# A change to a kernel

A Trainium2 kernel in Tile. Each change is traced through the code before it is run; then its result is given, and at the end why.

## The inputs

From the reference program:

~~~python
kernel_name = 'mk_cond_seq_d1_seqx_r2_a9e13e'
_drawn_inputs = setup_inputs
def setup_inputs(seed: int=0):
    np.random.seed(seed)
    _w = jnp.asarray
    def _rec_inputs():
        import jax
        import jax.numpy as jnp
        _rk = jax.random.key(seed)
        x = 7.22e-05 + 1 * jax.random.normal(jax.random.fold_in(_rk, 1), (2, 2048, 512), jnp.float32)
        _lenS = 2048 - jax.random.randint(jax.random.fold_in(_rk, 7), (2,), 0, max(1, 2048 // 4) + 1, jnp.int32)
        _lenS2 = 2048 - jax.random.randint(jax.random.fold_in(_rk, 8), (2,), 0, max(1, 2048 // 4) + 1, jnp.int32)
        cond_1024 = 0.0061147 + 1.02565 * jax.random.normal(jax.random.fold_in(_rk, 11), (2, 512), jnp.float32)
        return (x, cond_1024)
    x, cond_1024 = _rec_inputs()
    def _L0_cond_setup():
        import jax, jax.numpy as jnp
        import numpy as np
        DIM = 512
        FF_MULT = 2
        EPS = 1e-06
        def _ln(x):
            mu = jnp.mean(x, axis=-1, keepdims=True)
            var = jnp.mean(jnp.square(x - mu), axis=-1, keepdims=True)
            return (x - mu) * jax.lax.rsqrt(var + EPS)
        key = jax.random.key(seed)
        ks = jax.random.split(key, 12)
        b, n, d = (4, 1024, DIM)
        h = FF_MULT * d
        s = lambda fan_in: 1.0 / np.sqrt(fan_in)
        return {'x': jax.random.normal(ks[0], (b, n, d), jnp.float32), 't': jax.random.normal(ks[1], (b, d), jnp.float32), 'ada_w': jax.random.normal(ks[2], (d, 6 * d), jnp.float32) * s(d), 'ada_b': jnp.zeros((6 * d,), jnp.float32), 'ssm_w1': jax.random.normal(ks[3], (d, d), jnp.float32) * s(d), 'ssm_b1': jnp.zeros((d,), jnp.float32), 'ssm_w2': jax.random.normal(ks[4], (d, d), jnp.float32) * s(d), 'ssm_b2': jnp.zeros((d,), jnp.float32), 'ff_w1': jax.random.normal(ks[5], (d, h), jnp.float32) * s(d), 'ff_b1': jnp.zeros((h,), jnp.float32), 'ff_w2': jax.random.normal(ks[6], (h, d), jnp.float32) * s(h), 'ff_b2': jnp.zeros((d,), jnp.float32)}
    _L0_cond_all = _L0_cond_setup()
    _L0_cond_in = {k: v for k, v in _L0_cond_all.items() if k in ('ada_w', 'ada_b', 'ssm_w1', 'ssm_b1', 'ssm_w2', 'ssm_b2', 'ff_w1', 'ff_b1', 'ff_w2', 'ff_b2')}
    del _L0_cond_all
    return {'x': x, 'cond_1024': cond_1024, 'L0_cond_ada_w': _L0_cond_in['ada_w'], 'L0_cond_ada_b': _L0_cond_in['ada_b'], 'L0_cond_ssm_w1': _L0_cond_in['ssm_w1'], 'L0_cond_ssm_b1': _L0_cond_in['ssm_b1'], 'L0_cond_ssm_w2': _L0_cond_in['ssm_w2'], 'L0_cond_ssm_b2': _L0_cond_in['ssm_b2'], 'L0_cond_ff_w1': _L0_cond_in['ff_w1'], 'L0_cond_ff_b1': _L0_cond_in['ff_b1'], 'L0_cond_ff_w2': _L0_cond_in['ff_w2'], 'L0_cond_ff_b2': _L0_cond_in['ff_b2']}
def setup_inputs(seed=0):
    import zlib
    import numpy as np
    out = dict(_drawn_inputs(seed))
    spreads = {'L0_cond_ada_b': (0.0, 0.1),
     'L0_cond_ssm_b1': (0.0, 0.1),
     'L0_cond_ssm_b2': (0.0, 0.1),
     'L0_cond_ff_b1': (0.0, 0.1),
     'L0_cond_ff_b2': (0.0, 0.1)}
    factors = {}
    for name, (base, spread) in spreads.items():
        noise = np.random.default_rng([zlib.crc32(name.encode()), seed]).standard_normal(out[name].shape)
        drawn = base * np.exp(spread * noise) if base else spread * noise
        out[name] = jnp.asarray(drawn.astype(out[name].dtype))
    for name, factor in factors.items():
        out[name] = (out[name] * factor).astype(out[name].dtype)
    return out
~~~

## The kernel

This version passes the check below.

~~~python
from contextlib import ExitStack
import concourse.bass as bass
import concourse.tile as tile
from concourse import mybir
from concourse._compat import with_exitstack
from concourse.masks import make_identity
F32 = mybir.dt.float32
AF = mybir.ActivationFunctionType
ALU = mybir.AluOpType
EPS = 1e-06
@with_exitstack
def kernel_body(
    ctx: ExitStack,
    tc: tile.TileContext,
    x: bass.AP,
    cond: bass.AP,
    ada_w: bass.AP,
    ada_b: bass.AP,
    w1: bass.AP,
    b1: bass.AP,
    w2: bass.AP,
    b2: bass.AP,
    fw1: bass.AP,
    fb1: bass.AP,
    fw2: bass.AP,
    fb2: bass.AP,
    out: bass.AP,
):
    nc = tc.nc
    P = 128
    B, N, D = x.shape
    H = fw1.shape[1]
    KD = D // P
    KH = H // P
    C = 4
    TB = C * P
    HT = TB // 2
    NBLK = B * N // TB
    PER_B = N // TB
    NADA = ada_w.shape[1] // D
    const = ctx.enter_context(tc.tile_pool(name="const", bufs=1))
    big = ctx.enter_context(tc.tile_pool(name="big", bufs=8))
    sums = ctx.enter_context(tc.tile_pool(name="sums", bufs=5))
    work = ctx.enter_context(tc.tile_pool(name="work", bufs=1))
    small = ctx.enter_context(tc.tile_pool(name="small", bufs=3))
    ps_t = ctx.enter_context(tc.tile_pool(name="ps_t", bufs=2, space=bass.MemoryType.PSUM))
    ps_g = ctx.enter_context(tc.tile_pool(name="ps_g", bufs=2, space=bass.MemoryType.PSUM))
    ctx.enter_context(tc.manual_schedule())
    x_blk = x.flatten_outer_dims().rearrange("(i p c) d -> i p c d", p=P, c=C)
    out_blk = out.flatten_outer_dims().rearrange("(i p c) d -> i p c d", p=P, c=C)
    G = 32
    IDLE = 5
    R_COND, R_ADA = 0, B * KD
    R_B1 = R_ADA + NADA * KD
    R_FB1 = R_B1 + KD
    ROWS = R_FB1 + KH
    def big_tile(name):
        return big.tile([P, KD, D], F32, tag="big", name=name)
    xs = {}
    def load_x(i, pieces=1):
        xs[i] = big_tile(f"x_{i}")
        for s in range(pieces):
            c = slice(s * C // pieces, (s + 1) * C // pieces)
            nc.sync.dma_start(out=xs[i][:, c, :], in_=x_blk[i][:, c, :])
    ada = {}
    def load_ada(g):
        ada[g] = big_tile(f"ada_{g}")
        nc.sync.dma_start(
            out=ada[g], in_=ada_w[:, g * D : (g + 1) * D].rearrange("(k p) n -> p k n", p=P)
        )
    def load_w(name, w, t=None):
        if t is None:
            t = const.tile([P, w.shape[0] // P, w.shape[1]], F32, tag=name, name=name)
        nc.sync.dma_start(out=t, in_=w.rearrange("(k p) n -> p k n", p=P))
        return t
    def load_row(t, row):
        nc.sync.dma_start(out=t, in_=row.unsqueeze(0).to_broadcast([P, D]))
        return t
    rows = const.tile([ROWS, P], F32, tag="rows", name="rows")
    nc.scalar.dma_start(out=rows[R_COND:R_ADA, :], in_=cond.rearrange("b (k p) -> (b k) p", p=P))
    nc.scalar.dma_start(out=rows[R_ADA:R_B1, :], in_=ada_b.rearrange("(k p) -> k p", p=P))
    nc.scalar.dma_start(out=rows[R_B1:R_FB1, :], in_=b1.rearrange("(k p) -> k p", p=P))
    nc.scalar.dma_start(out=rows[R_FB1:ROWS, :], in_=fb1.rearrange("(k p) -> k p", p=P))
    ident = const.tile([P, P], F32, tag="ident", name="ident")
    make_identity(nc, ident)
    load_x(0, 2)
    load_ada(0)
    load_ada(1)
    w1_sb = load_w("w1", w1)
    load_ada(2)
    brows = big_tile("brows")
    nc.gpsimd.memset(brows[:, :2, :], 0.0)
    for n, g in enumerate((2, 5)):
        nc.scalar.dma_start(
            out=brows[:B, n, :], in_=ada_b[g * D : (g + 1) * D].unsqueeze(0).to_broadcast([B, D])
        )
    w2_sb = load_w("w2", w2)
    load_x(1)
    b2_bc = work.tile([P, D], F32, tag="gb", name="gb2_0", bufs=2)
    load_row(b2_bc, b2)
    load_ada(3)
    load_ada(4)
    fw1_sb = load_w("fw1", fw1)
    def ada_rows(g, bias):
        pa = ps_g.tile([P, D], F32, tag="x", name=f"pada_{g}")
        for k in range(KD):
            nc.tensor.matmul(
                pa[k * G : (k + 1) * G, :],
                silu[:, k, :],
                ada[g][:, k, :],
                start=True,
                stop=True,
                tile_position=(0, k * G),
            )
        t = work.tile([P, D], F32, tag="tmp", name=f"adarows_{g}", bufs=4)
        nc.vector.tensor_tensor(t, pa, bias, ALU.add)
        return t
    mods = {}
    def modulation(g0, part):
        g = g0 + part
        pa = ps_g.tile([P, D], F32, tag="x", name=f"pada_{g}")
        w = ada[g].rearrange("p k (n m q) -> p k m n q", n=KD, q=G)
        for k in range(KD):
            for m in range(P // G):
                nc.tensor.matmul(
                    pa[m * G : (m + 1) * G, :P],
                    silu[:, k, :],
                    w[:, k, m],
                    start=(k == 0),
                    stop=(k == KD - 1),
                    tile_position=(0, m * G),
                    skip_group_check=True,
                )
        turned = work.tile([P, KD, G], F32, tag="turned", name=f"turned_{g}", bufs=2)
        nc.vector.transpose(turned.rearrange("p n q -> p (n q)"), pa[:, :P])
        m = const.tile([P, KD, B], F32, tag=f"mod_{g0}_{part}", name=f"mod_{g0}_{part}")
        bias = colsT[:, R_ADA + g * KD : R_ADA + (g + 1) * KD]
        nc.vector.tensor_tensor(m, turned[:, :, :B], bias.unsqueeze(2).to_broadcast([P, KD, B]), ALU.add)
        mods[g0, part] = m
    gate = {}
    def gates(g, b, sums_g):
        pg = ps_t.tile([P, D], F32, tag="t", name=f"pgate_{g}_{b}")
        nc.tensor.matmul(pg, pick_bc[:, b, :], sums_g, start=True, stop=True)
        gate[g, b] = pg
        if b:
            gate[g, b] = work.tile([P, D], F32, tag="gate", name=f"gate_{g}_{b}", bufs=2)
            nc.scalar.activation(gate[g, b], pg, AF.Identity)
    def quarters(lo, hi, a, b):
        return {"11": lo[:, :, a], "12": hi[:, :, a], "21": lo[:, :, b], "22": hi[:, :, b]}
    def sums_of_first(q, s, eng):
        return [
            lambda: eng.tensor_tensor(s[1], q["11"], q["21"], ALU.subtract),
            lambda: eng.tensor_tensor(q["21"], q["21"], q["22"], ALU.add),
            lambda: eng.tensor_tensor(s[0], q["21"], q["11"], ALU.subtract),
            lambda: eng.tensor_tensor(s[2], q["12"], s[0], ALU.subtract),
        ]
    def sums_of_second(q, s, eng, last=None):
        last = last or eng
        return [
            lambda: eng.tensor_tensor(s[1], q["22"], q["12"], ALU.subtract),
            lambda: eng.tensor_tensor(q["12"], q["12"], q["11"], ALU.subtract),
            lambda: eng.tensor_tensor(s[0], q["22"], q["12"], ALU.subtract),
            lambda: last.tensor_tensor(s[2], q["21"], s[0], ALU.subtract),
        ]
    def first_operands(q, s):
        return {"P1": q["11"], "P2": q["12"], "P3": s[2], "P4": q["22"], "P5": q["21"], "P6": s[0], "P7": s[1]}
    def second_operands(q, s):
        return {"P1": q["11"], "P2": q["21"], "P3": q["22"], "P4": s[2], "P5": q["12"], "P6": s[0], "P7": s[1]}
    def thirds(t):
        return [t[:, j] for j in range(3)]
    def weight_of_first(name, w_sb):
        K, M = w_sb.shape[1], w_sb.shape[2]
        s = thirds(const.tile([P, 3, K // 2, M // 2], F32, tag=f"{name}_s", name=f"{name}_s"))
        lo, hi = w_sb[:, : K // 2, :], w_sb[:, K // 2 :, :]
        q = quarters(lo, hi, slice(0, M // 2), slice(M // 2, M))
        return first_operands(q, s), sums_of_first(q, s, nc.gpsimd)
    w2_s, fw2_s = [
        const.tile([P, 3, w.shape[0] // P // 2, D // 2], F32, tag=f"{n}_s", name=f"{n}_s")
        for n, w in (("w2", w2), ("fw2", fw2))
    ]
    def weight_of_second(w_sb, s, gt, engs):
        K = w_sb.shape[1]
        def fold(k):
            engs[k % len(engs)].tensor_tensor(w_sb[:, k, :], w_sb[:, k, :], gt, ALU.mult)
        ops = [lambda k=k: fold(k) for k in range(K)]
        lo, hi = w_sb[:, : K // 2, :], w_sb[:, K // 2 :, :]
        q = {
            "11": lo[:, :, : D // 2],
            "12": lo[:, :, D // 2 :],
            "21": hi[:, :, : D // 2],
            "22": hi[:, :, D // 2 :],
        }
        s = thirds(s)
        return second_operands(q, s), ops + sums_of_second(q, s, nc.gpsimd)
    Q = P // C
    ORDER = ("P1", "P2", "P6", "P5", "P7", "P3", "P4")
    BANK = {"P1": "y", "P6": "y", "P7": "y", "P4": "y", "P2": "x", "P5": "v", "P3": "v"}
    def group(name, kdim, lhs, rhs, after, hooks, parted=(), order=ORDER):
        ps = {}
        for p in order:
            b = BANK[p]
            fresh = b not in ps
            apart = p in parted
            if fresh:
                ps[b] = [
                    ps_g.tile([P, 2, HT], F32, tag=b, name=f"p{b}_{name}_{n}") for n in range(1 + apart)
                ]
            for j in range(2):
                for k in range(kdim):
                    nc.tensor.matmul(
                        ps[b][j * apart][:, j, :],
                        lhs(p, j, k),
                        rhs(p, j, k),
                        start=(fresh and j * (not apart) == 0 and k == 0),
                        stop=(p in ("P2", "P3", "P4") and k == kdim - 1),
                        skip_group_check=True,
                    )
                if apart:
                    after(p, {b: ps[b][j]}, slice(j, j + 1))
            if not apart:
                after(p, {b: ps[b][0]}, slice(0, 2))
            for op in hooks.get(p, ()):
                op()
    def hook(hooks, places, ops):
        for n, op in enumerate(ops):
            hooks.setdefault(places[min(n, len(places) - 1)], []).append(op)
    def tmp(name):
        return work.tile([P, 2, HT], F32, tag="tmp", name=name, bufs=4)
    class Norm:
        def __init__(self, i, which):
            self.i, self.which, self.name = i, which, f"{which}_{i}"
            self.xn = {}
        def stats(self):
            n = self.name
            self.mv = small.tile([P, C, nc.vector.BN_AGGR_DIM], F32, tag="mv", name=f"mv{n}")
            def op(c):
                st = small.tile([P, nc.vector.BN_STATS_DIM], F32, tag="st", name=f"st{n}_{c}")
                nc.vector.bn_stats(st, xs[self.i][:, c, :])
                nc.vector.bn_aggr(self.mv[:, c, :], st)
            return [lambda c=c: op(c) for c in range(C)]
        def scales(self, on_dve=False):
            n, v = self.name, nc.gpsimd
            ve = small.tile([P, C], F32, tag="ve", name=f"ve{n}")
            v.tensor_scalar(ve, self.mv[:, :, 1], EPS, None, ALU.add)
            r = small.tile([P, C], F32, tag="r", name=f"r{n}")
            v.tensor_tensor(r, ve, minus_half, ALU.pow)
            e = small.tile([P, C], F32, tag="e", name=f"e{n}")
            self.rstd = small.tile([P, C], F32, tag="rstd", name=f"rstd{n}")
            self.nmr = small.tile([P, C], F32, tag="nmr", name=f"nmr{n}")
            if on_dve:
                v = nc.vector
                v.tensor_tensor(e, r, ve, ALU.mult)
                v.scalar_tensor_tensor(e, e, -0.5, r, ALU.mult, ALU.mult)
                v.scalar_tensor_tensor(self.rstd, e, 1.5, r, ALU.add, ALU.mult)
                v.scalar_tensor_tensor(self.nmr, self.mv[:, :, 0], -1.0, self.rstd, ALU.mult, ALU.mult)
                return
            v.tensor_tensor(e, r, r, ALU.mult)
            v.tensor_tensor(e, e, ve, ALU.mult)
            v.tensor_scalar(e, e, -0.5, 1.5, ALU.mult, ALU.add)
            v.tensor_tensor(self.rstd, r, e, ALU.mult)
            v.tensor_tensor(self.nmr, self.mv[:, :, 0], self.rstd, ALU.mult)
            v.tensor_scalar(self.nmr, self.nmr, -1.0, None, ALU.mult)
        def blocks(self):
            return work.tile([P, C, KD, C, Q], F32, tag="blocks", name=f"blocks{self.name}")
        def normal(self, c, eng=None, on_pe=False):
            if c == 0:
                self.nT = big_tile(f"nT{self.name}")
                self.xn = self.blocks().rearrange("p m k c q -> p m (k c q)") if on_pe else self.nT
            t = self.xn[:, c, :]
            x_c = xs[self.i][:, c, :]
            if eng is None:
                nc.scalar.activation(
                    t, x_c, AF.Identity, bias=self.nmr[:, c : c + 1], scale=self.rstd[:, c : c + 1]
                )
            else:
                eng.tensor_scalar(
                    t, x_c, self.rstd[:, c : c + 1], self.nmr[:, c : c + 1], ALU.mult, ALU.add
                )
        def turn(self, c):
            if c == 0:
                self.bl = self.blocks()
            nc.vector.transpose(
                self.bl[:, :, :, c, :].rearrange("p m k q -> p k m q"),
                self.nT[:, c, :].rearrange("p (k m q) -> p k m q", k=KD, m=C),
            )
        def move(self):
            for a in range(C):
                for m in range(C):
                    nc.sync.dma_start(
                        out=self.nT[m * Q : (m + 1) * Q, a, :],
                        in_=self.bl[a * Q : (a + 1) * Q, m].rearrange("p k c q -> p (k c q)"),
                    )
        def transpose(self, k, pt=None):
            if pt is None:
                pt = ps_t.tile([P, TB], F32, tag="t", name=f"pt{self.name}_{k}")
            for c in range(C):
                nc.tensor.transpose(
                    pt[:, c * P : (c + 1) * P], self.xn[:, c, k * P : (k + 1) * P], ident
                )
            return pt
        def modulate(self, k, pt=None, eng=None):
            b = self.i // PER_B
            g0 = 0 if self.which == 1 else 3
            shift, scale = [mods[g0, part][:, k, b : b + 1] for part in range(2)]
            dst = self.nT.rearrange("p a (k c q) -> p a k c q", k=KD, c=C)[:, :, k]
            src = dst if pt is None else pt.rearrange("p (c a q) -> p a c q", c=C, a=C)
            if pt is None:
                dst = src = self.nT[:, :, k * P : (k + 1) * P]
            if eng is None:
                nc.scalar.activation(dst, src, AF.Identity, bias=shift, scale=scale)
            else:
                eng.tensor_scalar(dst, src, scale, shift, ALU.mult, ALU.add)
        def turned(self, on_dve=()):
            return [
                lambda k=k: self.modulate(k, self.transpose(k), nc.vector if k in on_dve else None)
                for k in range(KD)
            ]
        def moved(self):
            return [lambda k=k: self.modulate(k) for k in range(KD)]
        def summed(self, eng, last=None):
            s = thirds(sums.tile([P, 3, C, KD // 2, HT // C], F32, tag="s", name=f"nS{self.name}"))
            h = self.nT.rearrange("p a (k h r) -> p a k h r", k=KD, h=2)
            lo, hi = h[:, :, : KD // 2], h[:, :, KD // 2 :]
            q = {
                "11": lo[:, :, :, 0],
                "12": lo[:, :, :, 1],
                "21": hi[:, :, :, 0],
                "22": hi[:, :, :, 1],
            }
            self.ops = second_operands(q, s)
            return sums_of_second(q, s, eng, last)
    def hidden(name, rhs, wops, bT, func, lo, hi, g, hooks, order=ORDER):
        m0 = 2 * g
        half = bT.shape[1] // 2
        tmps = {}
        def bias(r):
            cols = bT[:, r * half + m0 : r * half + m0 + 2]
            return cols.unsqueeze(2).to_broadcast([P, 2, HT])
        def act(dst, src, col):
            nc.scalar.activation(dst[:, m0 : m0 + 2, col * HT : (col + 1) * HT], src, func)
        def after(p, ps, _):
            if p == "P1":
                tmps["s1"] = tmp(f"s1{name}")
                nc.vector.tensor_tensor(tmps["s1"], ps["y"], bias(0), ALU.add)
            elif p == "P2":
                nc.vector.tensor_tensor(tmps["s1"], ps["x"], tmps["s1"], ALU.add)
                act(lo, tmps["s1"], 0)
            elif p == "P6":
                tmps["u2"] = tmp(f"u2{name}")
                nc.vector.tensor_tensor(tmps["u2"], ps["y"], bias(0), ALU.add)
            elif p == "P5":
                tmps["s5"] = tmp(f"s5{name}")
                nc.vector.tensor_tensor(tmps["s5"], ps["v"], bias(1), ALU.add)
            elif p == "P7":
                nc.vector.tensor_tensor(tmps["s5"], ps["y"], tmps["s5"], ALU.add)
                act(hi, tmps["s5"], 1)
            elif p == "P3":
                nc.vector.tensor_tensor(tmps["u2"], ps["v"], tmps["u2"], ALU.add)
                act(lo, tmps["u2"], 1)
            else:
                for j in range(2):
                    nc.scalar.activation(
                        hi[:, m0 + j, :HT], ps["y"][:, j, :], func, bias=bT[:, half + m0 + j : half + m0 + j + 1]
                    )
        group(
            name,
            KD // 2,
            lambda p, j, k: wops[p][:, k, (m0 + j) * P : (m0 + j + 1) * P],
            lambda p, j, k: rhs[p][:, :, k, :].rearrange("p a (c q) -> p c a q", q=Q),
            after,
            hooks,
            order=order,
        )
    def residual(name, i, hops, wops, kdim, hooks, last=False, order=ORDER):
        xt = xs[i]
        F = D // 2
        q = {
            "11": xt[:, 0:2, :F],
            "12": xt[:, 0:2, F:],
            "21": xt[:, 2:4, :F],
            "22": xt[:, 2:4, F:],
        }
        dest = {"P1": "11", "P2": "11", "P6": "12", "P5": "22", "P7": "22", "P3": "12", "P4": "21"}
        def after(p, ps, js):
            d = q[dest[p]][:, js]
            nc.vector.tensor_tensor(d, ps[BANK[p]][:, js], d, ALU.add)
            if last and p in ("P7", "P4"):
                s = slice(2 + js.start, 2 + js.stop)
                f = slice(F, D) if p == "P7" else slice(0, F)
                nc.sync.dma_start(out=out_blk[i][:, s, f], in_=xt[:, s, f])
        parted = ("P1", "P6", "P7", "P4") if last else ()
        group(name, kdim, hops, lambda p, j, k: wops[p][:, k, :], after, hooks, parted, order)
    def biases(i, gb):
        return [
            lambda c=c: nc.gpsimd.tensor_tensor(xs[i][:, c, :], xs[i][:, c, :], gb, ALU.add)
            for c in range(C)
        ]
    def gate_bias(gt, row, name):
        t = work.tile([P, D], F32, tag="gb", name=name, bufs=2)
        load_row(t, row)
        nc.gpsimd.tensor_tensor(t, gt, t, ALU.mult)
        return t
    def store(i, half):
        s = slice(half * C // 2, (half + 1) * C // 2)
        nc.sync.dma_start(out=out_blk[i][:, s, :], in_=xs[i][:, s, :])
    class First:
        def __init__(self, i, rhs, hooks, order=ORDER):
            hA = big_tile(f"hA_{i}")
            self.i, self.lo, self.hi = i, hA[:, : KD // 2, :], hA[:, KD // 2 :, :]
            hidden(f"hA_{i}", rhs, w1_ops, b1T, AF.Gelu, self.lo, self.hi, 0, hooks, order)
        def summed(self, eng):
            s = thirds(sums.tile([P, 3, KD // 2, HT], F32, tag="s", name=f"hSA_{self.i}"))
            q = quarters(self.lo, self.hi, slice(0, HT), slice(HT, TB))
            self.ops = first_operands(q, s)
            return sums_of_first(q, s, eng)
        def __call__(self, p, j, k):
            return self.ops[p][:, k, j * P : (j + 1) * P]
    class Second:
        def __init__(self, i):
            self.i, self.lo, self.hi = i, big_tile(f"hClo_{i}"), big_tile(f"hChi_{i}")
            self.parts = {}
        def group(self, g, rhs, hooks):
            hidden(f"hC_{self.i}_{g}", rhs, fw1_ops, fb1T, AF.Gelu_apprx_tanh, self.lo, self.hi, g, hooks)
        def summed(self, g, eng):
            s = thirds(sums.tile([P, 3, 2, HT], F32, tag="s", name=f"hSC_{self.i}_{g}"))
            r = slice(2 * g, 2 * g + 2)
            q = quarters(self.lo[:, r, :], self.hi[:, r, :], slice(0, HT), slice(HT, TB))
            self.parts[g] = first_operands(q, s)
            return sums_of_first(q, s, eng)
        def __call__(self, p, j, k):
            return self.parts[k // 2][p][:, k % 2, j * P : (j + 1) * P]
    def run(ops):
        for op in ops:
            op()
    EARLY, ALL = ("P1", "P2", "P6", "P5", "P7"), ORDER
    FIRST = ("P1", "P2", "P5", "P6", "P7", "P3", "P4")
    n1 = {0: Norm(0, 1), 1: Norm(1, 1)}
    minus_half = const.tile([P, C], F32, tag="minus_half", name="minus_half")
    nc.gpsimd.memset(minus_half, -0.5)
    silu = const.tile([P, KD, G], F32, tag="silu", name="silu")
    nc.gpsimd.memset(silu, 0.0)
    unread = small.tile([P, C], F32, tag="unread", name="unread", bufs=1)
    nc.scalar.activation(unread, minus_half, AF.Silu)
    colsT = const.tile([P, ROWS], F32, tag="colsT", name="colsT")
    pt = ps_t.tile([P, 512], F32, tag="t", name="rowsT")
    b1T = colsT[:, R_B1:R_FB1]
    fb1T = colsT[:, R_FB1:ROWS]
    idle = ps_g.tile([P, C, P], F32, tag="v", name="idle")
    for n in range(IDLE):
        if n == IDLE - 1:
            nc.tensor.transpose(pt[:, :ROWS], rows, ident[:ROWS, :ROWS])
        nc.tensor.matmul(
            idle, ident, ident.unsqueeze(1).to_broadcast([P, C, P]), start=True, stop=True
        )
    run(n1[0].stats())
    nc.vector.tensor_copy(colsT, pt[:, :ROWS])
    nc.scalar.activation(
        silu[:, :, :B].rearrange("p k b -> p b k"),
        colsT[:, R_COND:R_ADA].rearrange("p (b k) -> p b k", b=B),
        AF.Silu,
    )
    for g in (1, 4):
        rows_g = colsT[:, R_ADA + g * KD : R_ADA + (g + 1) * KD]
        nc.vector.tensor_scalar(rows_g, rows_g, 1.0, None, ALU.add)
    pick = const.tile([P, B], F32, tag="pick", name="pick")
    nc.vector.tensor_reduce(
        pick,
        ident.rearrange("p (k q) -> p q k", q=G)[:, :B, :],
        axis=mybir.AxisListType.X,
        op=ALU.add,
    )
    pick_bc = const.tile([P, B, P], F32, tag="pick_bc", name="pick_bc")
    nc.vector.tensor_copy(pick_bc, pick.unsqueeze(2).to_broadcast([P, B, P]))
    n1[0].scales(on_dve=True)
    w1_ops, w1_sums = weight_of_first("w1", w1_sb)
    run(w1_sums)
    modulation(0, 0)
    for c in range(C):
        n1[0].normal(c, nc.vector if c % 2 else None, on_pe=True)
    modulation(0, 1)
    pts = {}
    def transposed(k):
        pts[k] = n1[0].transpose(k, ps_g.tile([P, TB], F32, tag="yv"[k % 2], name=f"pt1_0_{k}"))
    for k in range(KD):
        transposed(k)
    for k in range(KD):
        n1[0].modulate(k, pts[k], nc.vector if k % 2 else None)
    n1_sums = n1[0].summed(nc.vector)
    run(n1_sums[:2])
    load_ada(5)
    fw2_sb = load_w("fw2", fw2)
    gb, hA = {2: b2_bc}, {}
    found = {}
    def ssm_gate():
        gates(2, 0, found["rows"])
        found["w2"] = weight_of_second(w2_sb, w2_s, gate[2, 0], (nc.vector,))
        nc.vector.tensor_tensor(b2_bc, gate[2, 0], b2_bc, ALU.mult)
    def fold2(lo, hi):
        return [lambda k=k: found["w2"][1][k]() for k in range(lo, hi)]
    hooks = {}
    hook(hooks, ("P1",), n1_sums[2:3])
    hook(hooks, ("P2",), [lambda: found.update(rows=ada_rows(2, brows[:, 0, :]))] + n1_sums[3:])
    st = n1[1].stats()
    hook(hooks, ("P5",), [ssm_gate] + biases(0, b2_bc) + fold2(0, 2))
    hook(hooks, ("P6",), [lambda: gates(2, 1, found["rows"])] + fold2(2, 7))
    hook(hooks, ("P7",), st[:2])
    hook(hooks, ("P3",), st[2:])
    hA[0] = First(0, n1[0].ops, hooks, FIRST)
    w2_ops = found["w2"][0]
    hA_sums = hA[0].summed(nc.vector)
    hooks = {}
    hook(hooks, ("P1",), [n1[1].scales] + fold2(7, 8) + hA_sums[:2])
    hook(hooks, ("P2",), hA_sums[2:] + [lambda: modulation(3, 0)])
    hook(hooks, ("P2",), [lambda c=c: n1[1].normal(c, on_pe=True) for c in range(C)])
    hook(hooks, ("P6",), [lambda: modulation(3, 1)])
    hook(hooks, ("P7", "P3", "P4"), n1[1].turned())
    n2 = {0: Norm(0, 2)}
    st = n2[0].stats()
    hook(hooks, ("P3",), st[:2])
    residual("oA_0", 0, hA[0], w2_ops, KD // 2, hooks, order=FIRST)
    fw1_ops, fw1_sums = weight_of_first("fw1", fw1_sb)
    run(fw1_sums)
    run(n1[1].summed(nc.vector))
    hooks = {}
    hook(hooks, ("P1",), st[2:] + [n2[0].scales])
    hook(hooks, ("P2",), [lambda c=c: n2[0].normal(c, on_pe=True) for c in range(C)])
    hook(hooks, ("P2",), biases(1, gb[2]))
    hook(hooks, ("P6",), [lambda: found.update(rows=ada_rows(5, brows[:, 1, :]))])
    hook(hooks, ("P3", "P3", "P4", "P4"), n2[0].turned((1, 3)))
    hA[1] = First(1, n1[1].ops, hooks, FIRST)
    def ff_gate():
        for b in reversed(range(B)):
            gates(5, b, found["rows"])
        found["fw2"] = weight_of_second(fw2_sb, fw2_s, gate[5, 0], (nc.vector,))
    n2_sums = n2[0].summed(nc.vector, nc.gpsimd)
    run(n2_sums[:2])
    fb2_bc = work.tile([P, D], F32, tag="gb", name="gb5_0", bufs=2)
    load_row(fb2_bc, fb2)
    load_x(2)
    gb[5] = fb2_bc
    def fold5(lo, hi):
        return [lambda k=k: found["fw2"][1][k]() for k in range(lo, hi)]
    def gb5_0():
        nc.vector.tensor_tensor(fb2_bc, gate[5, 0], fb2_bc, ALU.mult)
    first_hooks = {}
    hook(first_hooks, ("P1",), [ff_gate])
    hook(first_hooks, ("P1", "P2"), n2_sums[2:])
    hook(first_hooks, ("P6", "P5", "P7", "P3"), fold5(0, 4))
    fold = None
    for i in range(NBLK):
        nxt, nx2, last = i + 1 < NBLK, i + 2 < NBLK, i + 1 == NBLK
        if nx2:
            n1[i + 2] = Norm(i + 2, 1)
        hooks = {} if i else first_hooks
        if nxt:
            hook(hooks, EARLY if i else ("P2",), hA[i + 1].summed(nc.gpsimd))
        if nx2:
            hook(hooks, ("P2", "P3", "P4"), n1[i + 2].stats())
        if fold:
            hook(hooks, ("P5", "P7"), fold[:2])
        hC = Second(i)
        hC.group(0, n2[i].ops, hooks)
        def second_group(hooks):
            if nx2:
                hook(hooks, ("P1",), [n1[i + 2].scales])
                hook(hooks, EARLY, [lambda c=c: n1[i + 2].normal(c) for c in range(C)])
                hook(hooks, ("P7", "P3", "P3", "P4"), [lambda c=c: n1[i + 2].turn(c) for c in range(C)])
                hook(hooks, ("P4",), [n1[i + 2].move])
            if i == 0:
                hook(hooks, ("P1", "P2", "P6", "P5"), fold5(4, 8))
                hook(hooks, ("P7",), fold5(8, 12) + [gb5_0] + biases(0, gb[5]))
            if fold:
                hook(hooks, EARLY, fold[2:6])
            hC.group(1, n2[i].ops, hooks)
        def ssm_residual(hooks):
            if nx2:
                hook(hooks, ("P7",), n1[i + 2].moved())
            if fold:
                hook(hooks, EARLY, fold[6:8])
                hook(hooks, ("P7",), fold[8:])
            n2[i + 1] = Norm(i + 1, 2)
            hook(hooks, ("P3", "P4"), n2[i + 1].stats())
            residual(f"oA_{i + 1}", i + 1, hA[i + 1], w2_ops, KD // 2, hooks)
        def norm_2(hooks, turns, then):
            hook(hooks, ("P1",), [n2[i + 1].scales] + [lambda c=c: n2[i + 1].normal(c) for c in range(C)])
            hook(hooks, turns, [lambda c=c: n2[i + 1].turn(c) for c in range(C)])
            hook(hooks, (then,), [n2[i + 1].move])
        early = nxt and not nx2
        hooks = {}
        hook(hooks, EARLY, hC.summed(0, nc.gpsimd))
        if early:
            ssm_residual(hooks)
            hooks = {}
            norm_2(hooks, ("P6", "P6", "P5", "P7"), "P7")
        second_group(hooks)
        if i == 0:
            fw2_ops = found["fw2"][0]
        hooks = {}
        hook(hooks, ("P1", "P1", "P1", "P2") if early else EARLY, hC.summed(1, nc.gpsimd))
        if nx2:
            ssm_residual(hooks)
            hooks = {}
        elif not nxt:
            for p in EARLY:
                run(hooks.get(p, ()))
            hooks = {}
        fold = None
        if nx2:
            norm_2(hooks, ("P2", "P2", "P6"), "P6")
        if i + 3 < NBLK:
            hook(hooks, ("P6",), [lambda: load_x(i + 3)])
        refold2 = (i + 2) % PER_B == 0 and nx2
        if refold2:
            hook(hooks, ("P1",), [lambda: load_w("w2", w2, w2_sb)])
        if nx2:
            if refold2:
                gb[2] = gate_bias(gate[2, (i + 2) // PER_B], b2, "gb2_1")
            hook(hooks, ("P1", "P2"), n1[i + 2].summed(nc.gpsimd))
            hook(hooks, ("P2", "P6"), biases(i + 2, gb[2]))
        if nxt:
            hook(hooks, ("P5" if early else "P3",), n2[i + 1].moved())
        hook(hooks, ("P3",), [lambda: store(i, 0)])
        residual(f"oC_{i}", i, hC, fw2_ops, KH // 2, hooks, last)
        if not last:
            store(i, 1)
        if nxt:
            run(n2[i + 1].summed(nc.vector if early else nc.gpsimd))
        refold5 = (i + 1) % PER_B == 0 and nxt
        if refold5:
            load_w("fw2", fw2, fw2_sb)
            gb[5] = gate_bias(gate[5, (i + 1) // PER_B], fb2, "gb5_1")
            fw2_ops, fold = weight_of_second(
                fw2_sb, fw2_s, gate[5, (i + 1) // PER_B], (nc.vector,)
            )
        hooks = {}
        if nxt:
            hook(hooks, EARLY, biases(i + 1, gb[5]))
        if refold2:
            w2_ops, w2_fold = weight_of_second(w2_sb, w2_s, gate[2, (i + 2) // PER_B], (nc.gpsimd,))
            hook(hooks, ALL, w2_fold)
        if nx2:
            hA[i + 2] = First(i + 2, n1[i + 2].ops, hooks)
        else:
            for p in ORDER:
                run(hooks.get(p, ()))
_INS = [
    "x",
    "cond_1024",
    "L0_cond_ada_w",
    "L0_cond_ada_b",
    "L0_cond_ssm_w1",
    "L0_cond_ssm_b1",
    "L0_cond_ssm_w2",
    "L0_cond_ssm_b2",
    "L0_cond_ff_w1",
    "L0_cond_ff_b1",
    "L0_cond_ff_w2",
    "L0_cond_ff_b2",
]
_OUTS = [((2, 2048, 512), "float32")]
def kernel(**inputs):
    import numpy as _np
    import concourse.bacc as _bacc
    import concourse.tile as _tile
    from concourse import mybir as _mybir
    from concourse.bass_utils import run_bass_kernel_spmd as _run
    nc = _bacc.Bacc("TRN2", target_bir_lowering=False, num_devices=1)
    arrays, args = {}, []
    for name in _INS:
        a = _np.ascontiguousarray(inputs[name])
        arrays[f"in_{name}_dram"] = a
        args.append(
            nc.dram_tensor(
                f"in_{name}_dram", a.shape, _mybir.dt.from_np(a.dtype), kind="ExternalInput"
            ).ap()
        )
    for i, (shape, dtype) in enumerate(_OUTS):
        dt = _mybir.dt.from_np(_np.dtype(dtype))
        args.append(nc.dram_tensor(f"out_{i}_dram", shape, dt, kind="ExternalOutput").ap())
    with _tile.TileContext(nc) as tc:
        kernel_body(tc, *args)
    r = _run(nc, [arrays], core_ids=[0])
    got = tuple(r.results[0][f"out_{i}_dram"] for i in range(len(_OUTS)))
    return got[0]
~~~

## The check

Each version is built for the chip and then run in the instruction-level simulator with its race detector on. The run must end, and the outputs must be finite and agree with the reference within bounds. A version can fail by a data race, a semaphore race, a deadlock, NaN or inf, wrong values, a read of memory that it has not written, or a refusal by the build. The simulator fills memory that was never written with NaN and refuses most reads of bytes that still belong to an earlier tile. Tile gives a tile its slot at its first write; tiles of one tag take their slots in the order in which the code first writes them, while other ready work may be reordered; a deadlock over slots is found when the kernel is built. The race detector takes semaphore waits and drains, with what follows from them, as order. Queue order serves between TensorE's matmuls and transposes, except in the row-tile case below; on another engine it does not order a compute instruction's write after an earlier compute instruction's read, whatever the distance. It also counts as data races, when nothing orders them, two engines on one PSUM bank and 32-partition quadrant, reads included; two matmuls from different row tiles of one tiling mode into one bank and quadrant; and two Pool instructions in which different Q7 cores both read or both write the same 16 partitions, the cores being counted from each operand's start partition. A wait on an engine's compute instruction covers its earlier compute instructions. Most reads of SBUF or PSUM bytes last written under another tensor's name are refused, padding included.

## Change 1, to the kernel above

~~~diff
--- before.py
+++ after.py
@@ -89,35 +89,24 @@
     w1_sb = load_w("w1", w1)
     load_ada(2)
     brows = big_tile("brows")
-    nc.gpsimd.memset(brows[:, :2, :], 0.0)
+    nc.gpsimd.memset(brows[:, 0, :], 0.0)
+    rows_bias = {}
     for n, g in enumerate((2, 5)):
-        nc.scalar.dma_start(
-            out=brows[:B, n, :], in_=ada_b[g * D : (g + 1) * D].unsqueeze(0).to_broadcast([B, D])
-        )
+        rows_bias[g] = brows[:, 0, n * P : (n + 1) * P]
+        parts = ada_b[g * D : (g + 1) * D].rearrange("(k m q) -> m k q", k=KD, q=G)
+        for m in range(P // G):
+            nc.scalar.dma_start(
+                out=rows_bias[g][m * G : m * G + B, :].rearrange("b (k q) -> b k q", k=KD),
+                in_=parts[m].unsqueeze(0).to_broadcast([B, KD, G]),
+            )
     w2_sb = load_w("w2", w2)
-    load_x(1)
     b2_bc = work.tile([P, D], F32, tag="gb", name="gb2_0", bufs=2)
     load_row(b2_bc, b2)
+    load_x(1)
     load_ada(3)
     load_ada(4)
     fw1_sb = load_w("fw1", fw1)
-    def ada_rows(g, bias):
-        pa = ps_g.tile([P, D], F32, tag="x", name=f"pada_{g}")
-        for k in range(KD):
-            nc.tensor.matmul(
-                pa[k * G : (k + 1) * G, :],
-                silu[:, k, :],
-                ada[g][:, k, :],
-                start=True,
-                stop=True,
-                tile_position=(0, k * G),
-            )
-        t = work.tile([P, D], F32, tag="tmp", name=f"adarows_{g}", bufs=4)
-        nc.vector.tensor_tensor(t, pa, bias, ALU.add)
-        return t
-    mods = {}
-    def modulation(g0, part):
-        g = g0 + part
+    def ada_rows(g):
         pa = ps_g.tile([P, D], F32, tag="x", name=f"pada_{g}")
         w = ada[g].rearrange("p k (n m q) -> p k m n q", n=KD, q=G)
         for k in range(KD):
@@ -131,20 +120,37 @@
                     tile_position=(0, m * G),
                     skip_group_check=True,
                 )
+        return pa[:, :P]
+    mods = {}
+    def modulation(g0, part):
+        g = g0 + part
+        rows_g = ada_rows(g)
         turned = work.tile([P, KD, G], F32, tag="turned", name=f"turned_{g}", bufs=2)
-        nc.vector.transpose(turned.rearrange("p n q -> p (n q)"), pa[:, :P])
+        nc.vector.transpose(turned.rearrange("p n q -> p (n q)"), rows_g)
         m = const.tile([P, KD, B], F32, tag=f"mod_{g0}_{part}", name=f"mod_{g0}_{part}")
         bias = colsT[:, R_ADA + g * KD : R_ADA + (g + 1) * KD]
         nc.vector.tensor_tensor(m, turned[:, :, :B], bias.unsqueeze(2).to_broadcast([P, KD, B]), ALU.add)
         mods[g0, part] = m
-    gate = {}
-    def gates(g, b, sums_g):
+    gate, gate_rows = {}, {}
+    def rows_of_gates(g):
+        r = const.tile([P, P], F32, tag=f"grows_{g}", name=f"grows_{g}")
+        nc.vector.tensor_tensor(r, ada_rows(g), rows_bias[g], ALU.add)
+        gate_rows[g] = r
+    def make_gate(g, b):
         pg = ps_t.tile([P, D], F32, tag="t", name=f"pgate_{g}_{b}")
-        nc.tensor.matmul(pg, pick_bc[:, b, :], sums_g, start=True, stop=True)
+        parts = pg.rearrange("p (n m q) -> p m n q", n=KD, q=G)
+        for m in range(P // G):
+            s = slice(m * G, (m + 1) * G)
+            nc.tensor.matmul(
+                parts[:, m],
+                pick[s, b, :],
+                gate_rows[g][s, :],
+                start=True,
+                stop=True,
+                tile_position=(m * G, 0),
+                skip_group_check=True,
+            )
         gate[g, b] = pg
-        if b:
-            gate[g, b] = work.tile([P, D], F32, tag="gate", name=f"gate_{g}_{b}", bufs=2)
-            nc.scalar.activation(gate[g, b], pg, AF.Identity)
     def quarters(lo, hi, a, b):
         return {"11": lo[:, :, a], "12": hi[:, :, a], "21": lo[:, :, b], "22": hi[:, :, b]}
     def sums_of_first(q, s, eng):
@@ -395,11 +401,9 @@
             lambda c=c: nc.gpsimd.tensor_tensor(xs[i][:, c, :], xs[i][:, c, :], gb, ALU.add)
             for c in range(C)
         ]
-    def gate_bias(gt, row, name):
-        t = work.tile([P, D], F32, tag="gb", name=name, bufs=2)
-        load_row(t, row)
-        nc.gpsimd.tensor_tensor(t, gt, t, ALU.mult)
-        return t
+    def gate_bias(g, b, row, name):
+        t = load_row(work.tile([P, D], F32, tag="gb", name=name, bufs=2), row)
+        return t, lambda: nc.vector.tensor_tensor(t, gate[g, b], t, ALU.mult)
     def store(i, half):
         s = slice(half * C // 2, (half + 1) * C // 2)
         nc.sync.dma_start(out=out_blk[i][:, s, :], in_=xs[i][:, s, :])
@@ -462,15 +466,14 @@
     for g in (1, 4):
         rows_g = colsT[:, R_ADA + g * KD : R_ADA + (g + 1) * KD]
         nc.vector.tensor_scalar(rows_g, rows_g, 1.0, None, ALU.add)
-    pick = const.tile([P, B], F32, tag="pick", name="pick")
+    pick = const.tile([P, B, P], F32, tag="pick", name="pick")
     nc.vector.tensor_reduce(
-        pick,
+        pick[:, :, 0],
         ident.rearrange("p (k q) -> p q k", q=G)[:, :B, :],
         axis=mybir.AxisListType.X,
         op=ALU.add,
     )
-    pick_bc = const.tile([P, B, P], F32, tag="pick_bc", name="pick_bc")
-    nc.vector.tensor_copy(pick_bc, pick.unsqueeze(2).to_broadcast([P, B, P]))
+    nc.vector.tensor_copy(pick[:, :, 1:], pick[:, :, 0:1].to_broadcast([P, B, P - 1]))
     n1[0].scales(on_dve=True)
     w1_ops, w1_sums = weight_of_first("w1", w1_sb)
     run(w1_sums)
@@ -492,17 +495,18 @@
     gb, hA = {2: b2_bc}, {}
     found = {}
     def ssm_gate():
-        gates(2, 0, found["rows"])
+        make_gate(2, 0)
         found["w2"] = weight_of_second(w2_sb, w2_s, gate[2, 0], (nc.vector,))
+    def gb2_0():
         nc.vector.tensor_tensor(b2_bc, gate[2, 0], b2_bc, ALU.mult)
     def fold2(lo, hi):
         return [lambda k=k: found["w2"][1][k]() for k in range(lo, hi)]
     hooks = {}
     hook(hooks, ("P1",), n1_sums[2:3])
-    hook(hooks, ("P2",), [lambda: found.update(rows=ada_rows(2, brows[:, 0, :]))] + n1_sums[3:])
+    hook(hooks, ("P2",), [lambda: rows_of_gates(2)] + n1_sums[3:])
     st = n1[1].stats()
-    hook(hooks, ("P5",), [ssm_gate] + biases(0, b2_bc) + fold2(0, 2))
-    hook(hooks, ("P6",), [lambda: gates(2, 1, found["rows"])] + fold2(2, 7))
+    hook(hooks, ("P5",), [ssm_gate] + fold2(0, 2))
+    hook(hooks, ("P6",), [gb2_0] + biases(0, b2_bc) + fold2(2, 7))
     hook(hooks, ("P7",), st[:2])
     hook(hooks, ("P3",), st[2:])
     hA[0] = First(0, n1[0].ops, hooks, FIRST)
@@ -525,12 +529,11 @@
     hook(hooks, ("P1",), st[2:] + [n2[0].scales])
     hook(hooks, ("P2",), [lambda c=c: n2[0].normal(c, on_pe=True) for c in range(C)])
     hook(hooks, ("P2",), biases(1, gb[2]))
-    hook(hooks, ("P6",), [lambda: found.update(rows=ada_rows(5, brows[:, 1, :]))])
+    hook(hooks, ("P6",), [lambda: rows_of_gates(5)])
     hook(hooks, ("P3", "P3", "P4", "P4"), n2[0].turned((1, 3)))
     hA[1] = First(1, n1[1].ops, hooks, FIRST)
     def ff_gate():
-        for b in reversed(range(B)):
-            gates(5, b, found["rows"])
+        make_gate(5, 0)
         found["fw2"] = weight_of_second(fw2_sb, fw2_s, gate[5, 0], (nc.vector,))
     n2_sums = n2[0].summed(nc.vector, nc.gpsimd)
     run(n2_sums[:2])
@@ -579,13 +582,17 @@
                 hook(hooks, EARLY, fold[6:8])
                 hook(hooks, ("P7",), fold[8:])
             n2[i + 1] = Norm(i + 1, 2)
-            hook(hooks, ("P3", "P4"), n2[i + 1].stats())
+            st = n2[i + 1].stats()
+            hook(hooks, ("P3", "P4"), st[:2] if early else st)
+            late_stats.extend(st[2:] if early else ())
             residual(f"oA_{i + 1}", i + 1, hA[i + 1], w2_ops, KD // 2, hooks)
         def norm_2(hooks, turns, then):
-            hook(hooks, ("P1",), [n2[i + 1].scales] + [lambda c=c: n2[i + 1].normal(c) for c in range(C)])
+            hook(hooks, ("P1",), late_stats + [n2[i + 1].scales])
+            hook(hooks, ("P1",), [lambda c=c: n2[i + 1].normal(c) for c in range(C)])
             hook(hooks, turns, [lambda c=c: n2[i + 1].turn(c) for c in range(C)])
             hook(hooks, (then,), [n2[i + 1].move])
         early = nxt and not nx2
+        late_stats = []
         hooks = {}
         hook(hooks, EARLY, hC.summed(0, nc.gpsimd))
         if early:
@@ -614,29 +621,34 @@
             hook(hooks, ("P1",), [lambda: load_w("w2", w2, w2_sb)])
         if nx2:
             if refold2:
-                gb[2] = gate_bias(gate[2, (i + 2) // PER_B], b2, "gb2_1")
+                b = (i + 2) // PER_B
+                gb[2], multiply = gate_bias(2, b, b2, f"gb2_{b}")
+                hook(hooks, ("P1",), [lambda: make_gate(2, b), multiply])
             hook(hooks, ("P1", "P2"), n1[i + 2].summed(nc.gpsimd))
             hook(hooks, ("P2", "P6"), biases(i + 2, gb[2]))
         if nxt:
             hook(hooks, ("P5" if early else "P3",), n2[i + 1].moved())
+        if early:
+            hook(hooks, ("P7", "P7", "P3", "P3"), n2[i + 1].summed(nc.vector))
         hook(hooks, ("P3",), [lambda: store(i, 0)])
         residual(f"oC_{i}", i, hC, fw2_ops, KH // 2, hooks, last)
         if not last:
             store(i, 1)
-        if nxt:
-            run(n2[i + 1].summed(nc.vector if early else nc.gpsimd))
+        if nx2:
+            run(n2[i + 1].summed(nc.gpsimd))
         refold5 = (i + 1) % PER_B == 0 and nxt
         if refold5:
             load_w("fw2", fw2, fw2_sb)
-            gb[5] = gate_bias(gate[5, (i + 1) // PER_B], fb2, "gb5_1")
-            fw2_ops, fold = weight_of_second(
-                fw2_sb, fw2_s, gate[5, (i + 1) // PER_B], (nc.vector,)
-            )
+            b = (i + 1) // PER_B
+            make_gate(5, b)
+            gb[5], multiply = gate_bias(5, b, fb2, f"gb5_{b}")
+            multiply()
+            fw2_ops, fold = weight_of_second(fw2_sb, fw2_s, gate[5, b], (nc.vector,))
         hooks = {}
         if nxt:
             hook(hooks, EARLY, biases(i + 1, gb[5]))
         if refold2:
-            w2_ops, w2_fold = weight_of_second(w2_sb, w2_s, gate[2, (i + 2) // PER_B], (nc.gpsimd,))
+            w2_ops, w2_fold = weight_of_second(w2_sb, w2_s, gate[2, b], (nc.vector,))
             hook(hooks, ALL, w2_fold)
         if nx2:
             hA[i + 2] = First(i + 2, n1[i + 2].ops, hooks)
~~~

### Trace

1. Hunks, in order. Here P=128, D=512, KD=4, G=32, B=2, NBLK=8, PER_B=4.
- a. `brows`: the memset covers `[:, 0, :]`. Eight ACT-queue DMAs fill `rows_bias[2]` (columns 0:128) and `rows_bias[5]` (128:256). `load_x(1)` moves after `load_row`.
- b. The old `ada_rows` goes. The matmul loop of `modulation` becomes `ada_rows(g)`, on tag "x" of `ps_g`.
- c. New `rows_of_gates` (const tiles `grows_2`, `grows_5`) and `make_gate` (four matmuls into one `ps_t` tile, tag "t"). The SBUF copy under tag "gate" is removed.
- d. `gate_bias` multiplies on VectorE, deferred.
- e. `pick` becomes [128, 2, 128]; `pick_bc` goes.
- f. First-block hooks: `gb2_0` and `biases(0, …)` move to P6; `rows_of_gates(2)`, `rows_of_gates(5)`, `make_gate(5, 0)`.
- g. `late_stats` and `n2[i + 1].summed` are re-hooked for the `early` trip.
- h. Refolds: `make_gate(2, b)` at i=2 and `make_gate(5, b)` at i=3; the w2 fold moves to VectorE.

2. Hunk a. `parts[m]` is [k, q] with ada_b index k·128 + m·32 + q. The destination is partitions m·32 and m·32+1 (0-1, 32-33, 64-65, 96-97), with 128 columns as (k q). Does `rows_of_gates` read unwritten bytes? It reads all 128 partitions of `brows[:, 0, 0:256]`, and `nc.gpsimd.memset(brows[:, 0, :], 0.0)` covers columns 0:512 under the same name. Nothing now reads `brows[:, 1, :]`. Closed.

3. Hunk b. `w[:, k, m]` is [128, n=4, q=32]. The output `pa[m*32:(m+1)*32, :128]` at partition m·32+b, column n·32+q, is the sum over k for feature n·128+m·32+q. This matches the bias layout of step 2, with n in the place of k. Each m is its own quadrant with its own `start=(k == 0)`, so no group clears the bits of another. All 32 columns of `silu[:, k, :]` are written (memset, then Silu), so every partition of `pa[:, :P]` is written, with zeros for b ≥ 2. The row position is 0 throughout, so these are column tiles. `grows_g` is written whole by one `tensor_tensor` with a single PSUM input.

4. Hunk e. The reduce over k of `ident[p, k·32+q]` for q<2 gives 1 where p mod 32 = b, and lands in `pick[:, :, 0]`. The copy reads column 0 and writes columns 1:128, disjoint elements, and Tile tracks the read after the write. `pick[s, b, :]` is then a [32, 128] operand with row b all ones. Every byte has a writer before `make_gate(2, 0)`.

5. Hunk c, values. For m: lhsT is `pick[32m:32m+32, b, :]` (K=32, M=128) and rhs is `gate_rows[g][32m:32m+32, :]` (N=128). The output at partition p, (n, q), is `grows[32m+b, n·32+q]`, written at column n·128+m·32+q of `pg`. That is the gate for that feature, broadcast over partitions. Each matmul has `start=True, stop=True`, which clears bits over the bank and not data. Nothing accumulates, so the four column sets coexist. The tile position row 32m equals the start partition of both operands, and column 0 equals the output's start. As arithmetic this is right.

6. Hunk c, banks. `pg = ps_t.tile([P, D], F32, …)` is 512 × 4 = 2048 bytes per partition, exactly one bank. The loop by hand:
- m=0: `tile_position=(0, 0)`, columns 0:32, 128:160, 256:288, 384:416, partitions 0-127.
- m=1: `(32, 0)`, columns 32:64, 160:192, and so on, partitions 0-127.
- m=2: `(64, 0)`. m=3: `(96, 0)`, columns 96:128 up to 480:512.

All four have the same shape, K=32 by M=128, so they are one tiling mode with four row tiles. All write the same bank in all four quadrants.

Does anything order m=0 before m=1? The check accepts queue order between TensorE's matmuls and transposes except across row tiles of one tiling mode in one bank and quadrant. The Trainium skill, "PSUM — Partial Sum Buffer", states that different row tiles cannot access one bank at once, that software must synchronise them, and that such writes raised the collision error at four or more fp32 columns. Disjoint columns do not help, since the unit is bank × quadrant. The Trainium skill, "TensorE: Matmul & The Clock Gate", states that matmuls in distinct row groups start a few nanoseconds apart and run concurrently.

Tile gives two TensorE instructions on one tile queue order only. The four matmuls are traced back to back with no drain and no other engine between them. The waits m=1 could carry are on `pick` and `grows_2`, both VectorE writes that precede m=0 and do not follow from it. The removed form was a single K=128 matmul, `nc.tensor.matmul(pg, pick_bc[:, b, :], sums_g, …)`, with no such pair.

Finding: m=0 and m=1 are an unordered pair on one bank and quadrant. It is first met in `ssm_gate` → `make_gate(2, 0)` at hook P5 of `hA_0`, and again in the three later calls.

7. Hunks d, f, h: slots of tag "t" (bufs=2), since a deadlock would be found at build, ahead of the race.
- `pgate_2_0` has its last readers at P6 of `hA_0` (`gb2_0`, and fold ops 2 and 3; ops 4-7 are SBUF sums). The next "t" tiles come at P7 of `oA_0`.
- `pgate_5_0` is written at P1 of `hC_0_0` and read until `gb5_0` at P7 of the second group. The loop uses `turn`/`move`/`moved`, which take no "t" tile.
- `pgate_2_1` is written at P1 of `oC_2` and last read by the w2 folds in `hA_4`.
- `pgate_5_1` is written after `oC_3` and read by `fold` during i=4.

At most two are live, and each release precedes the later demand. No cycle here.

8. Engines on the gates. All readers of `gate[g, b]` are now VectorE: `multiply`, `gb2_0`, `gb5_0`, and `fold` with `(nc.vector,)`. The GpSimd ops in `sums_of_second` and `biases` touch SBUF only. Each VectorE op has one PSUM input. Legal.

9. The closure on `b`. At i=2, `b = 1` is set before `oC_2` runs the lambda. `refold5` is (2+1) % 4 = 3, false, so `gate[2, b]` is `gate[2, 1]`. At i=3, b=1 for gate 5. In hook P1, `multiply` is appended before `biases(4, gb[2])` at P2 and P6. In `hA_0`, `gb2_0` precedes `biases(0, b2_bc)` in the P6 list. Tag "gb" (bufs=2): `gb2_1` takes the slot of `gb2_0`, last read by `biases(3, …)` at i=1. The indices hold.

10. Hunk g, i=6. `st[:2]` covers c=0 at P3 and c=1 at P4, whose rows 0:2 are final after P3 ("11", "12"). `st[2:]` runs at P1 of the next group, before `scales`, after P4 finished "21". `summed` is hooked at P7 and P3 of `oC_6`, after `moved()` at P5. Tag "s" (bufs=5) then holds `hSC_6_0`, `hSC_6_1` and `nS2_7`, with `nS2_6` and `hSA_7` already finished. For i<6 `nx2` still runs the sums, and i=7 needs none.

11. Space. Added per partition: two `grows` at 512 bytes. Removed: two "gate" slots at 2048 bytes. SBUF shrinks, and the PSUM tags are unchanged at 2 + 6 = 8 banks. `brows`, `ada_2` and `ada_5` are last read at the same hooks as before, so "big" lifetimes stand.

12. Weighing. Steps 2-5 and 7-11 close: no unwritten read, slot cycle or illegal operand appears in the printed lines, and the values are right. Step 6 leaves four row-tile matmuls into the one bank of `pgate_2_0` with only queue order between them, on every schedule. The forecast is a data race reported between the m=0 and m=1 matmuls of `make_gate(2, 0)`.

Verdict before the run: it fails with a data race (chance of passing: 7 in 100).

### Result

The version failed with a data race.

~~~text
PsumBankConflict: PSUM bank conflict (core 0): PE WRITE(pgate_2_0_297) and the earlier PE WRITE(pgate_2_0_297) both use PSUM bank 1, partitions 0-31, and nothing orders them: the earlier instruction is PE instruction #83 and engine PE is only synchronized with PE instructions through #78. PSUM collision: two Tensor Engine matmuls from different row tiles (stationary operands at SBUF partitions 0 and 32, tiling mode 32x128) write the same PSUM bank quadrant (partitions 0-127 and 0-127) without ordering. The PE array runs different row tiles of one tiling mode concurrently; on trn2 this is NRT error 1004 (PSUM_COLLISION) at 4 or more fp32 columns per matmul and silently wrong sums at 1-2 columns.
Prior Instruction I-298 :  PE Matmult wait:S[DVE_49]>=31 out=[dt.float32@pgate_2_0_297_set:[[512, 128], [128, 4], [1, 32]]] in=[dt.float32@grows_2_270_set:[[128, 32], [1, 128]], dt.float32@pick_155_set:[[256, 32], [1, 128]]] start_tensor_calc=True stop_tensor_calc=True tile_size=(32, 128) tile_position=(0, 0) 
Current Instruction I-299 :  PE Matmult out=[dt.float32@pgate_2_0_297_set+32:[[512, 128], [128, 4], [1, 32]]] in=[dt.float32@grows_2_270_set+4096:[[128, 32], [1, 128]], dt.float32@pick_155_set+8192:[[256, 32], [1, 128]]] start_tensor_calc=True stop_tensor_calc=True tile_size=(32, 128) tile_position=(32, 0) 
~~~

## Trying a fix

Step 6 found this fault. I-298 is m=0 and I-299 is m=1 of `make_gate(2, 0)`, stationary partitions 0 and 32, mode 32x128, both in bank 1 of `pgate_2_0`. PE is synchronized only through #78, before #83. A repair needs one row tile, so K=128 with a mask per m.

~~~diff
--- before.py
+++ after.py
@@ -141,12 +141,10 @@
         parts = pg.rearrange("p (n m q) -> p m n q", n=KD, q=G)
         for m in range(P // G):
-            s = slice(m * G, (m + 1) * G)
             nc.tensor.matmul(
                 parts[:, m],
-                pick[s, b, :],
-                gate_rows[g][s, :],
-                start=True,
+                pick[:, m, b, :],
+                gate_rows[g],
+                start=(m == 0),
                 stop=True,
-                tile_position=(m * G, 0),
                 skip_group_check=True,
             )
@@ -467,12 +465,9 @@
         rows_g = colsT[:, R_ADA + g * KD : R_ADA + (g + 1) * KD]
         nc.vector.tensor_scalar(rows_g, rows_g, 1.0, None, ALU.add)
-    pick = const.tile([P, B, P], F32, tag="pick", name="pick")
-    nc.vector.tensor_reduce(
-        pick[:, :, 0],
-        ident.rearrange("p (k q) -> p q k", q=G)[:, :B, :],
-        axis=mybir.AxisListType.X,
-        op=ALU.add,
+    pick = const.tile([P, P // G, B, P], F32, tag="pick", name="pick")
+    nc.vector.tensor_copy(
+        pick,
+        ident.rearrange("p (m q) -> p m q", q=G)[:, :, :B].unsqueeze(3).to_broadcast([P, P // G, B, P]),
     )
-    nc.vector.tensor_copy(pick[:, :, 1:], pick[:, :, 0:1].to_broadcast([P, B, P - 1]))
     n1[0].scales(on_dve=True)
     w1_ops, w1_sums = weight_of_first("w1", w1_sb)
~~~

Each matmul now spans all 128 rows, so queue order serves in all four gate calls. `pick[:, m, b, :]` is one only on row 32m+b; the other rows of `grows` are finite, so their products are zero. The first start clears the bank's bits and the disjoint columns overwrite. `pick` takes 4096 bytes and the two `grows` 1024, 5120 against the 5128 of the original's pick and gate tiles. The main risks are the four-dimensional copy and a hidden fault in the later refolds. Chance of passing: 86 in 100.

The patched version passed the check.

The run confirms that `make_gate` at K=128 on one row tile passes, values included, though it was not run on a chip. The patch cures the fault and gives up the K=32 split, with `pick` at 4096 bytes instead of 1024. "A repair needs one row tile" is too strong: a separate bank per row tile, or a wait, would also remove the race (neither was run, and the pools already hold all eight banks). `start=(m == 0)` was not tested alone. All four calls share the mended lines.

## Why change 1 failed

The rule stands in the message and in the Trainium skill, "PSUM — Partial Sum Buffer": different row tiles of one tiling mode must not write one bank and quadrant unordered, and the check takes no queue order between them. Before the change, one K=128 matmul per gate left no such pair.

A run on a chip would be expected to fail too: that page reports error 1004 from 4 fp32 columns per matmul, and these write 128 (not run on a chip).

The trace in hindsight. Step 6 decided it, with the right tile and pair, and it holds. It relied on two TensorE instructions getting queue order only; the second matmul, printed with no wait, agrees with that.

The failing version was built, which bears out step 7 on slot deadlocks, step 8 on operands and step 11 on space. Its run stopped at the race. The patched version then ran to the end with right values, with steps 2, 3 and 9 and the re-hooked sums of step 10 unchanged in it. It replaced the reduce of step 4 and the K=32 operands of step 5, so those two were not run to an output; the column layout of step 5 was kept and passed. No second fault showed.

To carry over. When matmuls differ in the row of their `tile_position`, as after a split of one K=128 matmul, list the PSUM bank and quadrants each one writes. Row tiles of one tiling mode that share a bank and quadrant can collide, and the check reports a race, even on disjoint columns unless a wait or drain separates them, whereas column tiles on separate quadrants do not.
